# A change to a kernel

A Trainium2 kernel in raw Bass. Each change is traced through the code before it is run; then its result is given, and at the end why.

## The inputs

From the reference program:

~~~python
kernel_name = 'mk_seq_postln_d1_jaxref_r4_5884d6'
~~~

The reference program's inputs, by name, type and shape:

~~~text
L0_attn_x: float32 [4, 2048, 256]
L0_attn_W_in: float32 [256, 1024]
L0_attn_conv_w: float32 [512, 4]
L0_attn_conv_b: float32 [512]
L0_attn_W_x: float32 [512, 48]
L0_attn_W_dt: float32 [16, 512]
L0_attn_b_dt: float32 [512]
L0_attn_A_log: float32 [512, 16]
L0_attn_D: float32 [512]
L0_attn_W_out: float32 [512, 256]
L0_ffn_w_gate: int32 [768, 256]
L0_ffn_w_up: int32 [768, 256]
L0_ffn_w_down: int32 [256, 768]
~~~

## The kernel

This version passes the check below. Parts that the changes do not touch are left out, as marked.

~~~python
from contextlib import ExitStack
import numpy as np
import concourse.bass as bass
from concourse import mybir
F32 = mybir.dt.float32
F32R = mybir.dt.float32r
F16 = mybir.dt.float16
I32 = mybir.dt.int32
ALU = mybir.AluOpType
ACT = mybir.ActivationFunctionType
P = 128
T = 512
TT = T // P
KCONV = 4
HALO = KCONV - 1
LN_EPS = 1e-5
W_SCALE = 1.0 / 127.0
EXP_SET = "natural_log_exp_and_others"
SILU_SET = "silu_and_others"
FILL_AT = {"xin0": (-1, -1), "xin1": (-1, 0), "xin2": (1, 1), "xin3": (4, 4), "yt0": (4,), "yt1": (6,), "yt2": (7,),
           "yt3": (7,), "conv0": (8,), "o0": (12, 12, 12, 13), "conv1": (14,), "o1": (17, 17, 17, 17),
           "o2": (17, 17, 17, 17), "o3": (18, 18, 18, 19), "conv2": (19,), "res0": (21, 21), "conv3": (22,),
           "res1": (24, 25), "res2": (25, 25), "res3": (26, 26), "x1t0": (31,), "x1t1": (31,), "gate0": (34, 34),
           "gate1": (34, 35), "gate2": (37, 37), "gate3": (38, 38), "gate4": (38, 38), "gate5": (38, 38),
           "dtb": (40, 41, 42, 43), "up0": (43, 43), "dt0": (45,), "ct": (46,), "up1": (46, 46), "dt1": (46,),
           "up2": (48, 49), "dt2": (49,), "up3": (50, 50), "up4": (52, 52), "up5": (52, 52), "dt3": (52,),
# ... lines 27 to 29 left out
FRONT = ("xin", "conv", "res", "dtb", "ct", "dt")
# ... lines 31 to 33 left out
F_AT = {name: n for n, name in enumerate(F_FILLS)}
K_AT = {name: n for n, name in enumerate(K_FILLS)}
FILL_BANKS, HT_BANKS = 2, 2
REST = 3
TURN_AT, ADD_AT, WEIGH_AT, BACK_AT = (4, 4, 5, 6), (5, 6, 7), (6,), (9,)
GT = 3
READ_AT = {"conv0": 12, "conv1": 18, "conv2": 22, "conv3": 26, "ct": 48, "down0": 57, "down1": 60, "down2": 60,
           "down3": 62, "dt0": 48, "dt1": 50, "dt2": 52, "dt3": 57, "dtb": 45, "gate0": 37, "gate1": 37, "gate2": 39,
           "gate3": 40, "gate4": 41, "gate5": 41, "o0": 15, "o1": 18, "o2": 18, "o3": 21, "res0": 25, "res1": 27,
           "res2": 29, "res3": 29, "up0": 45, "up1": 48, "up2": 50, "up3": 51, "up4": 52, "up5": 52, "x1t0": 32,
           "x1t1": 33, "xin0": 3, "xin1": 3, "xin2": 5, "xin3": 6, "yt0": 5, "yt1": 6, "yt2": 8, "yt3": 8}
# ... lines 45 to 52 stand in the diff
assert len(FIRST_FILLS) % FIRST_BANKS == 0
STORE_AT = max(BEAT["norm"][1] + 1 - 64, 0)
AHEAD = 2
SILUS = sorted(BEAT[name] for name in ("silu uz", "silu gate"))
SAVE_AT = 3
assert all(b - a > AHEAD + 1 for a, b in zip(SILUS, SILUS[1:]))
def due(names, beat):
    return [name for name in names if READ_AT[name] == beat]
# ... lines 61 to 65 left out
def in_steps(at, beat, first, last):
    return not (first if beat < at else last)
def tiles_due(kind, beat):
    return [n for n, at in enumerate(BEAT[kind]) if at == beat]
def mamba_swiglu(nc, x, x_t, w_in, conv_w, conv_b, w_x, w_dt, b_dt, a_log, d_skip, w_out, w_gate_t, w_up_t,
                 w_down_t, out):
    rows, DM = x.shape
    DI = w_out.shape[0]
    NS = a_log.shape[1]
    R = w_dt.shape[0]
    HID = w_down_t.shape[0]
    SEQ = 2048
    NCH = rows // T
    PER_SEQ = SEQ // T
    KK, DB, HB = DM // P, DI // P, HID // P
# ... lines 81 to 83 left out
    PIECE = 2
# ... lines 85 to 88 left out
    XB, XC = 32, 64
    XD = P
# ... lines 91 to 97 left out
    with ExitStack() as ctx:
# ... lines 99 to 102 left out
        def sem(name):
            return ctx.enter_context(nc.semaphore(name))
# ... lines 105 to 109 left out
        wg_s = sb("wg_s", [P, KK, HID], F32R)
        wu_s = sb("wu_s", [P, KK, HID], F32R)
        wd_s = sb("wd_s", [P, HB, DM])
        convw_s = sb("convw_s", [P, DB, GROUPS])
        convb_s = sb("convb_s", [P, DB])
# ... lines 115 to 118 left out
        ident = sb("ident", [P, P])
        eps_s = sb("eps_s", [P, 1])
        xt_s = sb("xt_s", [P, KK, T])
        xin = sb("xin", [P, DB, HALO + T + HALO])
# ... lines 123 to 126 left out
        du = sb("du", [P, 2, DB, T])
        xd = sb("xd", [XD, T])
        ct = sb("ct", [P, 2, TT, NS])
        brep = sb("brep", [P, 2, PIECE, T])
# ... lines 131 to 134 left out
        acc = sb("acc", [P, 2, REST, DI])
        gt = sb("gt", [P, GT, DI])
        kb = sb("kb", [P, HB, T])
        xr = sb("xr", [P, 2, TT, DM])
        x1t = sb("x1t", [P, 2, KK, T], F32R)
        row_sum, neg_mean, sq = sb("row_sum", [P, 2, TT]), sb("neg_mean", [P, TT]), sb("sq", [P, TT])
        rstd = sb("rstd", [P, TT])
        nmr = sb("nmr", [P, TT])
        da = [bank(f"da{n}") for n in range(2)]
# ... lines 144 to 147 left out
        win_loaded, res_loaded = sem("win_loaded"), sem("res_loaded")
        conv_loaded, w_loaded = sem("conv_loaded"), sem("w_loaded")
        small_loaded = sem("small_loaded")
        ones_set, wdt_zero = sem("ones_set"), sem("wdt_zero")
        ident_zero, ident_ready, tiles_set = sem("ident_zero"), sem("ident_ready"), sem("tiles_set")
        taps_ready, a_exp, a_ready, w_ready = sem("taps_ready"), sem("a_exp"), sem("a_ready"), sem("w_ready")
        da_ready, dbu_ready, h_ready = sem("da_ready"), sem("dbu_ready"), sem("h_ready")
        ht_ready, acc_begun, acc_done = sem("ht_ready"), sem("acc_begun"), sem("acc_done")
        first_turned, gt_ready, gt_back, first_done = (sem(name) for name in
                                                       ("first_turned", "gt_ready", "gt_back", "first_done"))
        carry_saved, zeros_set = sem("carry_saved"), sem("zeros_set")
        first_loaded = [sem(f"first_loaded{m}") for m in range(DB)]
# ... lines 160 to 165 stand in the diff
        b_loaded = [sem(f"b_loaded{n}") for n in range(2)]
        xr_loaded = [sem(f"xr_loaded{n}") for n in range(2)]
        kp_ready, skip_done = sem("kp_ready"), sem("skip_done")
        y_ready, res1_done = sem("y_ready"), sem("res1_done")
        high_cut, high_ready, low_ready = sem("high_cut"), sem("high_ready"), sem("low_ready")
        gate_raw, gate_ready, hid_ready = sem("gate_raw"), sem("gate_ready"), sem("hid_ready")
        res2_done, mean_ready, sq_done = sem("res2_done"), sem("mean_ready"), sem("sq_done")
        rstd_step, nmr_ready, x1_ready = sem("rstd_step"), sem("nmr_ready"), sem("x1_ready")
# ... lines 174 to 180 stand in the diff
        def xt_place(c):
            return kb[:, 0:KK, :] if isinstance(c, int) and c == 1 else xt_s[:, :, :]
        def tap_rows(c, m, rows):
            if isinstance(c, int) and c == 0 and m:
                return (h[rows, 0, :, 0:T], h[rows, 1, :, 0:T], dbu[rows, :, :])[m - 1]
            return xs[rows, :, :]
        def after(eng, semaphore, value):
            if not isinstance(value, int) or value > 0:
                eng.wait_ge(semaphore, value)
        def fill_bank(name):
            return fill_banks[FILLS.index(name) % FILL_BANKS]
        def front_bank(c, name):
            if isinstance(c, int) and c == 0:
                return (fill_banks + ht + [ht_first, y_first])[FIRST_AT[name] % FIRST_BANKS]
            return fill_bank(name)
        def front_filled(c, name):
            if isinstance(c, int) and c == 0:
                return FIRST_AT[name] + 1
            return c * NF + (F_AT[name] + 1)
        def ahead(beat):
            for start in SILUS:
                if start < beat <= start + AHEAD:
# ... lines 203 to 210 stand in the diff
            unit.tensor_tensor(d, d, du[:, par, m, :], ALU.add).then_inc(delta_ready, 1)
            eng.wait_ge(delta_ready, c * DB + m + 1)
            unit.tensor_tensor(du[:, par, m, :], d, u[:, par, m, :], ALU.mult).then_inc(du_ready, 1)
        def steps(step):
            for i in range(NCH):
                step(i, i % 2)
        @block.sync
        def _(sp):
            def load_xt(c):
                sp.dma_start(xt_place(c), xt_v[:, :, bass.ds(c * T, T)]).then_inc(xt_loaded, 16)
            def tokens(flat, start):
                return flat[bass.ds(start, T * DM)].rearrange("(t p d) -> p t d", p=P, t=TT)
            def load_x(c, par):
                sp.dma_start(xr[:, par, :, :], tokens(x_flat, c * (T * DM))).then_inc(xr_loaded[par], 16)
            def store(c, par):
                sp.wait_ge(o_ready, TT * (c + 1))
                sp.dma_start(tokens(out_flat, c * (T * DM)), xr[:, par, :, :]).then_inc(out_stored, 16)
            def shift_xin(c, m):
                if m == 0 or isinstance(c, int) and c == 0:
# ... lines 230 to 236 stand in the diff
                for half in range(2):
                    after(sp, b_loaded[half], 8 * NB * c)
                after(sp, xd_ready, 2 * c + 2)
                sp.dma_start(b_rows, xd[XB:XB + NS, :]).then_inc(b_written, 16)
            def spread_b(c, p, later=0):
                if p == 0:
                    after(sp, b_written, c * 16 + 16 * (later + 1))
                    if later:
                        after(sp, dbu_ready, (c * 8 + (NB - 1)) * (NH // 8))
                else:
                    after(sp, dbu_ready, c * NH + (later * NH + (p - 1) * PIECE * DB))
                sp.dma_start(brep[:, p % 2, :, :],
                             b_rows[p * PIECE:(p + 1) * PIECE, :].partition_broadcast(P))\
                    .then_inc(b_loaded[p % 2], 16)
            load_xt(0)
            w_in_v = w_in.rearrange("(k p) n -> p k n", p=P)
            sp.dma_start(win_s[:, :, 0:DI], w_in_v[:, :, 0:DI]).then_inc(win_loaded, 16)
            sp.dma_start(convw_s[:, :, :], conv_w.rearrange("p (m g) -> p m g", m=DB)).then_inc(conv_loaded, 16)
            sp.dma_start(convb_s[:, :], conv_b).then_inc(conv_loaded, 16)
            sp.dma_start(win_s[:, :, DI:2 * DI], w_in_v[:, :, DI:2 * DI]).then_inc(res_loaded, 16)
            w_x_v = w_x.rearrange("(m p) n -> p m n", p=P)
            sp.dma_start(wx_s[:, :, 0:R], w_x_v[:, :, 0:R]).then_inc(small_loaded, 16)
            sp.dma_start(wx_s[:, :, XB:XB + NS], w_x_v[:, :, R:R + NS]).then_inc(small_loaded, 16)
            sp.dma_start(wx_s[:, :, XC:XC + NS], w_x_v[:, :, R + NS:R + 2 * NS]).then_inc(small_loaded, 16)
            sp.wait_ge(wdt_zero, 1)
            sp.dma_start(wdt_s[0:R, :], w_dt).then_inc(small_loaded, 16)
            sp.dma_start(wdt_s[R:R + 1, :], b_dt.rearrange("(a n) -> a n", a=1)).then_inc(small_loaded, 16)
            sp.dma_start(a_s[:, :, :], a_log.rearrange("(m p) n -> p m n", p=P)).then_inc(small_loaded, 16)
# ... lines 265 to 279 stand in the diff
                + [(max(READ_AT[f"xin{m}"] - 1, FILL_AT[f"conv{m - 1}"][-1] + 1 if m else 0), ("xin", m))
                   for m in range(DB)]
                + [(STORE_AT, ("store", 0)), (STORE_AT + 6, ("load x", 0))]
                + [(max(FILL_AT["xin3"][-1], FILL_AT["res3"][-1]) + 1, ("xt", 0)),
                   (max(READ_AT["dtb"], PIECE * DB * (NB - 2) + 1), ("write b", 0))])]
            def step(i, par):
                first, last = [isinstance(i, int) and i == c for c in (0, NCH - 1)]
                for kind, n in SP_ORDER:
                    if kind == "b":
                        spread_b(i, n)
                    elif kind == "next b" and not last:
                        spread_b(i, n, 1)
                    elif kind == "xin" and not last:
                        shift_xin(i + 1, n)
                    elif kind == "write b" and not last:
                        write_b(i + 1)
                    elif kind == "store" and not (isinstance(i, int) and i < 2):
                        store(i - 2, par)
                    elif kind == "load x" and not (isinstance(i, int) and i < 2):
                        sp.wait_ge(out_stored, 16 * (i - 1))
                        load_x(i, par)
                    elif kind == "xt" and not (isinstance(i, int) and i + 2 >= NCH):
                        after(sp, fp_ready, (i + 1) * NF + max(F_AT[name] for name in ("xin3", "res3")) + 1)
# ... lines 303 to 305 left out
            for t in range(TT):
                sp.wait_ge(o_ready, TT * (NCH - 1) + t + 1)
                sp.dma_start(out[(NCH - 1) * T + t * P:(NCH - 1) * T + (t + 1) * P, :], xr[:, (NCH - 1) % 2, t, :])\
                    .then_inc(out_stored, 16)
            sp.wait_ge(xt_loaded, 16 * NCH)
            sp.wait_ge(out_stored, 16 * (NCH - 1) + 16 * TT)
            sp.wait_ge(b_written, 16 * NCH)
        @block.tensor
        def _(pe):
# ... lines 315 to 330 left out
            def wait_bank(i, name):
# ... lines 332 to 337 left out
                while True:
                    n -= FILL_BANKS
                    if n < 0:
                        n = max(k for k in range(len(FILLS)) if (k - n) % FILL_BANKS == 0)
                        back_by += 1
                        if isinstance(i, int) and i - back_by < -1:
# ... lines 344 to 346 left out
                    if isinstance(i, int) and not 0 <= i + later < NCH or not front and seen:
# ... lines 348 to 353 left out
            def in_proj(c, name, m, k):
# ... lines 355 to 357 left out
                mm = nc.tensor.matmul(front_bank(c, name)[:, :], win_s[:, k, m * P:(m + 1) * P], xt_place(c)[:, k, :],
                                      start=(k == 0), stop=(k == KK - 1))
                if k == KK - 1:
                    mm.then_inc(fp_ready, 1)
            def conv(c, name, m):
                if isinstance(c, int) and c == 0:
                    pe.wait_ge(first_loaded[m], 16 * KCONV)
                else:
                    if m + 1 < DB:
                        pe.wait_ge(xin_ready, c * (DB + 1) + (m + 3))
                    pe.wait_ge(xs_loaded, 16 * KCONV * DB * (c - 1) + 16 * KCONV * (m + 1))
                wait_bank(c - 1, name)
                for g in range(GROUPS):
                    mm = nc.tensor.matmul(front_bank(c, name)[g * GROUP:(g + 1) * GROUP, :], taps[:, m, g, :],
# ... lines 372 to 379 stand in the diff
                if m == DB - 1:
                    mm.then_inc(fp_ready, 1)
            def turn_c(c):
                pe.wait_ge(xd_ready, 2 * c + 2)
                wait_bank(c - 1, "ct")
                for t in range(TT):
                    mm = nc.tensor.transpose(front_bank(c, "ct")[:, t * NS:(t + 1) * NS],
                                             xd[XC:XC + NS, t * P:(t + 1) * P], ident[XC:XC + NS, XC:XC + NS])
                mm.then_inc(fp_ready, 1)
            def dt_proj(c, name, m):
                pe.wait_ge(xd_ready, 2 * c + 2)
                wait_bank(c - 1, name)
                nc.tensor.matmul(front_bank(c, name)[:, :], wdt_s[:, m * P:(m + 1) * P], xd[:, :],
                                 start=True, stop=True).then_inc(fp_ready, 1)
            def turn_sum(c, name, par, m):
                pe.wait_ge(acc_done, (c + 1) * NSUM)
                wait_bank(c + 1, name)
                for t in range(REST):
                    mm = nc.tensor.transpose(fill_bank(name)[:, t * P:(t + 1) * P],
                                             acc[:, par, t, m * P:(m + 1) * P], ident[:, :])
                mm.then_inc(kp_ready, 1)
            def out_proj(c, name, t, m):
# ... lines 402 to 404 left out
                mm = nc.tensor.matmul(fill_bank(name)[:, 0:DM], kb[:, m, t * P:(t + 1) * P], wout_s[:, m, :],
# ... lines 406 to 408 left out
            def turn_x1(c, name, par, k):
                pe.wait_ge(x1_ready, (c + 1) * TT)
# ... lines 411 to 415 left out
            def hidden(c, name, w, n, k):
                if k == 0:
                    pe.wait_ge(high_ready, (c + 1) * KK)
                    pe.wait_ge(low_ready, (c + 1) * KK)
# ... lines 420 to 470 left out
            def turn(bank, n, t):
                for m in range(DB):
                    mm = nc.tensor.transpose(bank[:, m * P:(m + 1) * P], h[:, n % 2, m, t * P:(t + 1) * P], ident[:, :])
                return mm
            def turn_first(i, n):
                pe.wait_ge(h_ready, i * NH + (n + 1) * DB)
                after(pe, gt_ready, i * NS + n)
                turn(ht_first, n, 0).then_inc(first_turned, 1)
            def turn_rest(i, n, t):
# ... lines 480 to 484 left out
                else:
                    after(pe, acc_done, i * NSUM + (before if before < 0 else before - REST) + 1)
                turn(ht[q % HT_BANKS], n, t).then_inc(ht_ready, 1)
            def turn_back(i, n):
                if n == 0:
                    after(pe, first_done, i * DB)
                pe.wait_ge(gt_ready, i * NS + n + 1)
                for m in range(DB):
                    mm = nc.tensor.matmul(y_first[:, m * P:(m + 1) * P], lhsT=gt[:, (i * NS + n) % GT, m * P:(m + 1) * P],
                                          rhs=ident[:, :], is_transpose=True, start=(n == 0 and m == 0),
                                          stop=(n == NS - 1 and m == DB - 1), skip_group_check=True)
                mm.then_inc(gt_back, 1)
            def turns(i, beat, first, last):
                for t, at in enumerate(TURN_AT):
                    due_now = state_due(at, i, beat)
                    if due_now is not None and in_steps(at, beat, first, last):
                        if t:
                            turn_rest(*due_now, t)
                        else:
                            turn_first(*due_now)
# ... lines 505 to 538 stand in the diff
                    if not (isinstance(i, int) and i + 2 >= NCH):
                        fill_ahead(i, beat)
            steps(step)
            for beat in range(NH):
                turns(NCH, beat, False, True)
                fill(NCH, (NCH - 1) % 2, beat, False, True)
        @block.scalar
        def _(act):
            def copy(dst, src):
                return nc.scalar.activation(dst, src, ACT.Copy)
            def front(c, par, beat):
                if beat == 0:
                    start = T + (HALO if c % PER_SEQ == 0 else 0)
                    after(act, xin_ready, c * (DB + 1))
                    copy(xin[:, :, 0:HALO], xin[:, :, start:start + HALO]).then_inc(xin_ready, 1)
                read_front(c, par, due(F_FILLS, beat))
            def read_front(c, par, names):
                for name in names:
                    m = int(name[-1]) if name[-1].isdigit() else 0
                    b = front_bank(c, name)
                    act.wait_ge(fp_ready, front_filled(c, name))
                    if name[:3] == "xin":
# ... lines 561 to 566 stand in the diff
                        after(act, skip_done, (c - 2) * DB + m + 1)
                        nc.scalar.activation(u[:, par, m, :], b[:, :], ACT.Identity,
                                             bias=convb_s[:, m:m + 1]).then_inc(conv_raw, 1)
                    elif name == "dtb":
                        after(act, b_written, 16 * c)
                        nc.scalar.activation(xd[:, :], b[0:XD, :], ACT.Identity, bias=ones_row[:, 0:1])\
                            .then_inc(xd_ready, 2)
                    elif name == "ct":
                        copy(ct[:, par, :, :], b[:, 0:TT * NS].rearrange("p (t n) -> p t n", n=NS))\
                            .then_inc(ct_ready, 1)
# ... lines 577 to 600 stand in the diff
                    act.wait_ge(nmr_ready, 2 * c + 1)
                elif isinstance(c, int):
                    after(act, nmr_ready, 2 * c)
                nc.scalar.activation(neg_mean[:, :], row_sum[:, which, :], ACT.Copy, scale=-1.0 / DM)\
                    .then_inc(mean_ready, 1)
            def reciprocal_std(c, par, which):
                if which:
                    act.wait_ge(x1_ready, TT * (c + 1))
                elif isinstance(c, int):
                    after(act, o_ready, TT * c)
                act.wait_ge(mean_ready, 2 * c + which + 1)
                for t in range(TT):
                    nc.scalar.activation(squares[:, t, :], xr[:, par, t, :], ACT.Square, bias=neg_mean[:, t:t + 1],
                                         accum_out=sq[:, t:t + 1]).then_inc(sq_done, 1)
                act.wait_ge(sq_done, TT * (2 * c + which + 1))
                nc.scalar.activation(rstd[:, :], sq[:, :], ACT.Ln, bias=eps_s[:, 0:1], scale=1.0 / DM)\
# ... lines 617 to 619 left out
            def normalise(c, par, which, done):
                act.wait_ge(nmr_ready, 2 * c + which + 1)
                for t in range(TT):
                    nc.scalar.activation(xr[:, par, t, :], xr[:, par, t, :], ACT.Identity, bias=nmr[:, t:t + 1],
                                         scale=rstd[:, t:t + 1]).then_inc(done, 1)
            def back(c, par, beat):
                alone = isinstance(c, int) and c == NCH - 1
                for name in due(K_FILLS, beat):
                    n = int(name[-1])
                    b = fill_bank(name)
                    if name[:3] == "x1t":
                        act.wait_ge(kp_ready, c * NK + K_AT[name] + 1)
                        copy(high16(n), b[:, :]).then_inc(high_cut, 1)
                        act.wait_ge(high_cut, c * KK + n + 1)
# ... lines 634 to 642 left out
            def tile_norm(c, par, which, t):
                k = which * TT + t
                if which:
                    act.wait_ge(x1_ready, TT * (c + 1))
                else:
                    act.wait_ge(o_ready, TT * c)
# ... lines 649 to 651 left out
                act.wait_ge(sq_done, TT * 2 * c + k + 1)
# ... lines 653 to 666 left out
            def exp(i, par, beat):
                n, m = beat // DB, beat % DB
                if n == 0:
                    act.wait_ge(delta_ready, i * DB + m + 1)
                slot = ahead(beat)
                if slot is None:
                    dst, used = da[beat % 2], beat - 2
                    while ahead(used) is not None:
                        used -= 2
                else:
                    dst = da_ahead[:, slot, :]
                    window = SILUS.index(beat - slot - 1)
                    used = (SILUS[window - 1] - (0 if window else NH)) + 1 + slot
                after(act, h_ready, i * NH + used + 1)
                nc.scalar.activation(dst[:, :], delta[:, par, m, :], ACT.Exp, scale=a_s[:, m, n:n + 1])\
                    .then_inc(da_ready, 1)
            def weigh(i, par, n):
# ... lines 684 to 686 left out
                after(act, gt_back, i * NS + n + 1 - GT)
                nc.scalar.activation(gt[:, (i * NS + n) % GT, :], ht_first[:, :], ACT.Copy, scale=ct[:, par, 0, n:n + 1])\
                    .then_inc(gt_ready, 1)
            def begin_sum(i, par, k):
                act.wait_ge(ct_ready, i + 1)
                act.wait_ge(ht_ready, i * NREST + k + 1)
                nc.scalar.activation(acc[:, par, k, :], ht[k % HT_BANKS][:, :], ACT.Copy, scale=ct[:, par, 1 + k, 0:1])\
                    .then_inc(acc_begun, 1)
            def sums(i, par, beat, first, last):
                due_now = state_due(WEIGH_AT[0], i, beat)
                if due_now is not None and in_steps(WEIGH_AT[0], beat, first, last):
                    c, n = due_now
                    weigh(c, par if beat >= WEIGH_AT[0] else 1 - par, n)
                for k in range(REST):
                    if beat == ADD_AT[k] and not last:
                        begin_sum(i, par, k)
            nc.scalar.preload_act_table_set(SILU_SET)
# ... lines 704 to 725 stand in the diff
                    if not first:
                        back(i - 1, 1 - par, beat)
                    if not last:
                        front(i + 1, 1 - par, beat)
# ... lines 730 to 739 stand in the diff
                    nc.scalar.preload_act_table_set(SILU_SET)
                sums(NCH, NCH % 2, beat, False, True)
                norms(NCH - 2, NCH % 2, NH + beat)
                back(NCH - 1, (NCH - 1) % 2, beat)
                if beat == READ_AT["gate5"]:
                    nc.scalar.preload_act_table_set(EXP_SET)
        @block.gpsimd
        def _(pool):
            nc.gpsimd.memset(ident[:, :], 0.0).then_inc(ident_zero, 1)
            pool.wait_ge(ident_zero, 1)
            nc.gpsimd.affine_select(out=ident[:, :], in_=ident[:, :], compare_op=ALU.not_equal, fill=1.0, base=0,
                                    pattern=[[-1, P]], channel_multiplier=1).then_inc(ident_ready, 1)
            def gate_y(c, par, m):
                if m == 0:
                    pool.wait_ge(z_ready, c + 1)
                pool.wait_ge(first_done, c * DB + m + 1)
                pool.wait_ge(skip_done, c * DB + m + 1)
                nc.gpsimd.tensor_tensor(kb[:, m, :], kb[:, m, :], z[:, par, m, :], ALU.mult).then_inc(y_ready, 1)
            def times_b(i, par, beat):
# ... lines 759 to 761 left out
                if n % PIECE == 0 and m == 0:
                    piece = n // PIECE
                    pool.wait_ge(b_loaded[piece % 2], 8 * NB * i + 16 * (piece // 2 + 1))
                after(pool, h_ready, i * NH + beat + 1 - DBU)
                nc.gpsimd.tensor_tensor(dbu[:, beat % DBU, :], du[:, par, m, :],
                                        brep[:, n // PIECE % 2, n % PIECE, :], ALU.mult).then_inc(dbu_ready, 1)
            def shift(c, which):
                pool.wait_ge(mean_ready, 2 * c + which + 1)
                pool.wait_ge(rstd_step, 2 * (2 * c + which + 1))
                nc.gpsimd.tensor_tensor(nmr[:, :], neg_mean[:, :], rstd[:, :], ALU.mult).then_inc(nmr_ready, 1)
# ... lines 772 to 775 left out
            def step(i, par):
                first, last = [isinstance(i, int) and i == c for c in (0, NCH - 1)]
# ... lines 778 to 800 left out
        def _(dve):
# ... lines 802 to 808 left out
            def skip(par, m, times, y, done):
                nc.vector.scalar_tensor_tensor(out=kb[:, m, times], in0=u[:, par, m, times], scalar=d_s[:, m:m + 1],
                                               in1=y, op0=ALU.mult, op1=ALU.add).then_inc(done, 1)
# ... lines 812 to 814 left out
            def back(c, par, beat):
# ... lines 816 to 818 left out
                for name in due(K_FILLS, beat):
                    n, m = K_AT[name], int(name[-1])
                    if name[:2] == "yt":
# ... lines 822 to 825 left out
                        if alone:
                            dve.wait_ge(z_ready, c + 1)
# ... lines 828 to 850 left out
                for k in tiles_due("x1 low", beat):
                    dve.wait_ge(high_cut, c * KK + k + 1)
                    nc.vector.tensor_tensor(x1t[:, 1, k, :], fill_bank(f"x1t{k}")[:, :], high16(k), ALU.subtract)\
                        .then_inc(low_ready, 1)
            def tile_shift(c, which, t):
                k = which * TT + t
                dve.wait_ge((res1_done, res2_done)[which], (c + which) * TT + t + 1)
                dve.wait_ge(nmr_ready, 2 * c + (TT if which else 0))
# ... lines 859 to 864 left out
            def scan(i, beat):
# ... lines 866 to 872 left out
                nc.vector.tensor_tensor_scan(h[:, n % 2, m, 0:T], da[beat % 2][:, :] if slot is None
                                             else da_ahead[:, slot, :], dbu[:, beat % DBU, :],
                                             carry[:, n, m:m + 1], ALU.mult, ALU.add).then_inc(h_ready, 1)
            def sum_states(i, par, n, k):
# ... lines 877 to 884 left out
                nc.vector.scalar_tensor_tensor(out=acc[:, par, k, :], in0=ht[q % HT_BANKS][:, :],
                                               scalar=ct[:, par, 1 + k, n:n + 1], in1=acc[:, par, k, :],
                                               op0=ALU.mult, op1=ALU.add).then_inc(acc_done, 1)
            def sums(i, par, beat, first, last):
                for k, at in enumerate(ADD_AT):
                    due_now = state_due(at, i, beat)
                    if due_now is not None and in_steps(at, beat, first, last):
# ... lines 892 to 894 left out
            nc.vector.memset(carry[:, :, :], 0.0).then_inc(tiles_set, 1)
            nc.vector.memset(xin[:, :, T:T + 2 * HALO], 0.0).then_inc(tiles_set, 1)
            nc.vector.memset(wx_s[:, :, R:XB], 0.0).then_inc(tiles_set, 1)
            nc.vector.memset(wx_s[:, :, XB + NS:XC], 0.0)
            nc.vector.memset(wx_s[:, :, XC + NS:XD], 0.0).then_inc(tiles_set, 1)
            nc.vector.memset(ones_row[:, :], 0.0).then_inc(ones_set, 1)
            dve.wait_ge(ones_set, 1)
            nc.vector.memset(ones_row[0:XB, :], 1.0).then_inc(ones_set, 1)
# ... lines 903 to 905 left out
            nc.vector.memset(eps_s[:, :], LN_EPS).then_inc(tiles_set, 1)
            nc.vector.memset(row_sum[:, :, :], 0.0).then_inc(res2_done, TT)
            dve.wait_ge(res2_done, TT)
            dve.wait_ge(tiles_set, 5)
            dve.wait_ge(ident_ready, 1)
            dve.wait_ge(conv_loaded, 32)
            nc.vector.tensor_reduce(eye[:, :], ident[:, :].rearrange("p (j k) -> p j k", k=KCONV), mybir.AxisListType.X,
                                    ALU.add).then_inc(eye_ready, 1)
            dve.wait_ge(eye_ready, 1)
            for m in range(DB):
# ... lines 916 to 934 stand in the diff
            steps(step)
            for beat in range(NH):
                sums(NCH, NCH % 2, beat, False, True)
                back(NCH - 1, (NCH - 1) % 2, beat)
def groups_apart(w):
    xin, res = w[:, :w.shape[1] // 2], w[:, w.shape[1] // 2:]
    xin = xin.reshape(w.shape[0], -1, KCONV, P // KCONV).swapaxes(2, 3).reshape(xin.shape)
    return np.concatenate([xin, res], axis=1)
def taps_first(w):
    group = P // KCONV
    return w.reshape(-1, group, KCONV).transpose(1, 2, 0).reshape(P, -1)
# ... lines 946 to 970 left out
~~~

## The check

Each version is built for the chip and then run in the instruction-level simulator with its race detector on. The run must end, and the outputs must be finite and agree with the reference within bounds. A version can fail by a data race, a semaphore race, a deadlock, NaN or inf, wrong values, a read of memory that it has not written, or a refusal by the build. The simulator fills memory that was never written with NaN and refuses most reads of bytes that still belong to an earlier tile.

## Change 1, to the kernel above

~~~diff
--- before.py
+++ after.py
@@ -45,8 +45,9 @@
 BEAT = {"gate y": [8, 10, 12, 14], "times u": [54, 55, 59, 61], "x1 low": [33, 33], "mean": [23, 64],
         "rstd": [24, 64], "shift": [26, 65], "norm": [27, 68], "silu uz": 31, "silu gate": 43,
         "first skip": [6, 6, 8, 8]}
-FIRST_FILLS = ["xin0", "xin1", "xin2", "xin3", "conv0", "res0", "conv1", "res1", "conv2", "res2", "conv3", "res3",
-               "dtb", "dt0", "dt1", "dt2", "dt3", "ct"]
+FIRST_FILLS = ["xin0", "xin1", "xin2", "xin3", "conv0", "conv1", "conv2", "conv3", "dtb", "dt0", "dt1", "dt2", "dt3",
+               "ct", "res0", "res1", "res2", "res3"]
+WARM = 20
 FIRST_AT = {name: n for n, name in enumerate(FIRST_FILLS)}
 FIRST_BANKS = FILL_BANKS + HT_BANKS + 2
 assert sorted(FIRST_FILLS) == sorted(F_FILLS)
@@ -160,6 +161,7 @@
         eye_ready, xs_loaded = sem("eye_ready"), sem("xs_loaded")
         xt_loaded, fp_ready, xin_ready = sem("xt_loaded"), sem("fp_ready"), sem("xin_ready")
         res_raw, conv_raw, u_ready, z_ready = sem("res_raw"), sem("conv_raw"), sem("u_ready"), sem("z_ready")
+        first_b_ready, rows_set = sem("first_b_ready"), sem("rows_set")
         xd_ready, ct_ready, softplus_step = sem("xd_ready"), sem("ct_ready"), sem("softplus_step")
         relu_ready = sem("relu_ready")
         delta_ready, du_ready, b_written = sem("delta_ready"), sem("du_ready"), sem("b_written")
@@ -174,7 +176,10 @@
         o_ready, out_stored = sem("o_ready"), sem("out_stored")
         block = ctx.enter_context(nc.Block())
         def integers(n):
-            return acc[:, n, :, :].rearrange("p t d -> p (t d)")[:, 0:KK * HID].rearrange("p (k n) -> p k n", k=KK)
+            flat = (kb[:, KK:KK + 3, :].rearrange("p n t -> p (n t)"), z[:, 1, :, :].rearrange("p m t -> p (m t)"))[n]
+            return flat[:, 0:KK * HID].rearrange("p (k n) -> p k n", k=KK)
+        def row_of_b(n):
+            return acc[:, 0, n, 0:P]
         def high16(k):
             return kb[:, HB - KK + k, :].bitcast(F16)[:, 0:T]
         squares = kb[:, HB - 1, :].bitcast(mybir.dt.bfloat16).rearrange("p (t d) -> p t d", t=TT)
@@ -203,8 +208,10 @@
                     return beat - start - 1
             return None
         def times_u(eng, unit, c, par, m):
-            if m == 0:
-                eng.wait_ge(u_ready, c + 1)
+            if isinstance(c, int) and c == 0:
+                eng.wait_ge(conv_raw, m + 1)
+            elif m == 0:
+                eng.wait_ge(u_ready, c)
             d = delta[:, par, m, :]
             eng.wait_ge(relu_ready, c * DB + m + 1)
             eng.wait_ge(softplus_step, (c * DB + m + 1) * 3)
@@ -230,7 +237,7 @@
                     sp.wait_ge(xin_ready, c * (DB + 1) + (m + 2))
                 else:
                     sp.wait_ge(fp_ready, c * NF + (F_AT[f"conv{m - 1}"] + 1))
-                for k in range(KCONV):
+                for k in range(0, KCONV, 2 if isinstance(c, int) and c == 0 else 1):
                     sp.dma_start(tap_rows(c, m, slice(k, P, KCONV)), xin[:, m, k:k + T])\
                         .then_inc(first_loaded[m] if isinstance(c, int) and c == 0 else xs_loaded, 16)
             def write_b(c):
@@ -265,15 +272,15 @@
             sp.dma_start(d_s[:, :], d_skip).then_inc(small_loaded, 16)
             for m in range(DB):
                 shift_xin(0, m)
+            write_b(0)
+            sp.wait_ge(b_written, 16)
+            spread_b(0, 1)
             sp.dma_start(wout_s[:, :, :], w_out.rearrange("(m p) n -> p m n", p=P)).then_inc(w_loaded, 16)
             for tile, w in ((integers(0), w_gate_t), (integers(1), w_up_t), (wd_s[:, :, :], w_down_t)):
                 sp.dma_start(tile.bitcast(I32), w.rearrange("(k p) n -> p k n", p=P)).then_inc(w_loaded, 16)
             load_xt(1)
             load_x(0, 0)
             load_x(1, 1)
-            write_b(0)
-            spread_b(0, 0)
-            spread_b(0, 1)
             SP_ORDER = [kind for _, kind in sorted(
                 [(PIECE * DB * (p - 1), ("b", p)) for p in range(2, NB)]
                 + [(NH - PIECE * DB + PIECE * DB * p, ("next b", p)) for p in range(2)]
@@ -372,8 +379,11 @@
                                           tap_rows(c, m, slice(0, P))[:, g, :], start=True, stop=True)
                 mm.then_inc(fp_ready, 1)
             def dt_b(c, par, m):
+                if isinstance(c, int) and c == 0:
+                    pe.wait_ge(conv_raw, m + 1)
+                elif m == 0:
+                    pe.wait_ge(u_ready, c)
                 if m == 0:
-                    pe.wait_ge(u_ready, c + 1)
                     wait_bank(c - 1, "dtb")
                 mm = nc.tensor.matmul(front_bank(c, "dtb")[0:XD, :], wx_s[:, m, :], u[:, par, m, :],
                                       start=(m == 0), stop=(m == DB - 1))
@@ -505,34 +515,48 @@
                 due_now = state_due(BACK_AT[0], i, beat)
                 if due_now is not None and in_steps(BACK_AT[0], beat, first, last):
                     turn_back(*due_now)
+            def first_b(n):
+                nc.tensor.matmul(da[n][:, :], row_of_b(n), xd[:, :],
+                                 start=True, stop=True).then_inc(first_b_ready, 1)
+            pe.wait_ge(ident_ready, 1)
+            for n in range(WARM):
+                nc.tensor.transpose(da[1][:, n % TT * P:(n % TT + 1) * P], ident[:, :], ident[:, :])
             pe.wait_ge(win_loaded, 16)
-            pe.wait_ge(ident_ready, 1)
             for m in range(DB):
                 for k in range(KK):
                     in_proj(0, f"xin{m}", m, k)
             pe.wait_ge(taps_ready, DB * GROUPS)
+            pe.wait_ge(rows_set, PIECE)
+            pe.wait_ge(small_loaded, 16 * 7)
+            pe.wait_ge(tiles_set, 5)
+            conv(0, "conv0", 0)
+            for m in range(1, DB):
+                conv(0, f"conv{m}", m)
+                dt_b(0, 0, m - 1)
+            dt_b(0, 0, DB - 1)
+            dt_proj(0, "dt0", 0)
+            for n in range(PIECE):
+                first_b(n)
+            for m in range(1, DB):
+                dt_proj(0, f"dt{m}", m)
+            turn_c(0)
             pe.wait_ge(res_loaded, 16)
             for m in range(DB):
-                conv(0, f"conv{m}", m)
+                if m == 0:
+                    pe.wait_ge(relu_ready, DB)
                 for k in range(KK):
                     in_proj(0, f"res{m}", DB + m, k)
-            pe.wait_ge(small_loaded, 16 * 7)
-            pe.wait_ge(tiles_set, 5)
-            for m in range(DB):
-                dt_b(0, 0, m)
-            for m in range(DB):
-                dt_proj(0, f"dt{m}", m)
-            turn_c(0)
             for n, name in enumerate(FIRST_FILLS[-FIRST_BANKS:]):
                 if n == FILL_BANKS:
                     for beat in range(NH):
                         fill_ahead(-1, beat)
                 s, _, count = taken[name]
                 pe.wait_ge(s, count)
-            pe.wait_ge(w_loaded, 16 * 4)
-            pe.wait_ge(w_ready, 3)
             def step(i, par):
                 first, last = [isinstance(i, int) and i == c for c in (0, NCH - 1)]
+                if isinstance(i, int) and i == 1:
+                    pe.wait_ge(w_loaded, 16 * 4)
+                    pe.wait_ge(w_ready, 3)
                 for beat in range(NH):
                     turns(i, beat, first, False)
                     fill(i, 1 - par, beat, not last, not first)
@@ -561,6 +585,8 @@
                         act.wait_ge(xin_ready, c * (DB + 1) + 1)
                         copy(xin[:, m, HALO:HALO + T], b[:, :]).then_inc(xin_ready, 1)
                     elif name[:3] == "res":
+                        if isinstance(c, int) and c == 1 and m == 0:
+                            act.wait_ge(w_ready, 2)
                         after(act, y_ready, (c - 2) * DB + m + 1)
                         copy(z[:, par, m, :], b[:, :]).then_inc(res_raw, 1)
                     elif name[:4] == "conv":
@@ -577,24 +603,23 @@
                     else:
                         d = delta[:, par, m, :]
                         done = (c * DB + m) * 3
-                        nc.scalar.activation(du[:, par, m, :], b[:, :], ACT.Relu).then_inc(relu_ready, 1)
+                        if not (isinstance(c, int) and c == 0):
+                            nc.scalar.activation(du[:, par, m, :], b[:, :], ACT.Relu).then_inc(relu_ready, 1)
                         nc.scalar.activation(d, b[:, :], ACT.Abs).then_inc(softplus_step, 1)
                         act.wait_ge(softplus_step, done + 1)
                         nc.scalar.activation(d, d, ACT.Exp, scale=-1.0).then_inc(softplus_step, 1)
                         act.wait_ge(softplus_step, done + 2)
                         nc.scalar.activation(d, d, ACT.Ln, bias=1.0).then_inc(softplus_step, 1)
             def silu_uz(c, par):
-                nc.scalar.preload_act_table_set(SILU_SET)
                 act.wait_ge(conv_raw, (c + 1) * DB)
                 nc.scalar.activation(u[:, par, :, :], u[:, par, :, :], ACT.Silu).then_inc(u_ready, 1)
+                silu_z(c, par)
+            def silu_z(c, par):
                 act.wait_ge(res_raw, (c + 1) * DB)
                 nc.scalar.activation(z[:, par, :, :], z[:, par, :, :], ACT.Silu).then_inc(z_ready, 1)
-                nc.scalar.preload_act_table_set(EXP_SET)
             def silu_g(c):
-                nc.scalar.preload_act_table_set(SILU_SET)
                 act.wait_ge(gate_raw, (c + 1) * HB)
                 nc.scalar.activation(kb[:, :, :], kb[:, :, :], ACT.Silu).then_inc(gate_ready, 1)
-                nc.scalar.preload_act_table_set(EXP_SET)
             def minus_mean(c, which):
                 act.wait_ge((res1_done, res2_done)[which], (c + which + 1) * TT)
                 if which:
@@ -704,22 +729,32 @@
             act.wait_ge(conv_loaded, 32)
             act.wait_ge(tiles_set, 5)
             copy(xin[:, :, 0:HALO], xin[:, :, T:T + HALO]).then_inc(xin_ready, 1)
-            read_front(0, 0, FIRST_FILLS[:FIRST_AT["conv3"] + 1])
-            act.wait_ge(conv_raw, DB)
-            nc.scalar.activation(u[:, 0, :, :], u[:, 0, :, :], ACT.Silu).then_inc(u_ready, 1)
-            read_front(0, 0, ["res3"])
-            act.wait_ge(res_raw, DB)
-            nc.scalar.activation(z[:, 0, :, :], z[:, 0, :, :], ACT.Silu).then_inc(z_ready, 1)
+            for m in range(DB):
+                read_front(0, 0, [f"xin{m}"])
+                act.wait_ge(xin_ready, m + 2)
+                for k in range(1, KCONV, 2):
+                    act.dma_start(tap_rows(0, m, slice(k, P, KCONV)), xin[:, m, k:k + T]).then_inc(first_loaded[m], 16)
+            for m in range(DB):
+                act.wait_ge(fp_ready, front_filled(0, f"conv{m}"))
+                nc.scalar.activation(u[:, 0, m, :], front_bank(0, f"conv{m}")[:, :], ACT.Silu,
+                                     bias=convb_s[:, m:m + 1]).then_inc(conv_raw, 1)
             nc.scalar.preload_act_table_set(EXP_SET)
             act.wait_ge(small_loaded, 16 * 7)
             nc.scalar.activation(a_s[:, :, :], a_s[:, :, :], ACT.Exp).then_inc(a_exp, 1)
-            read_front(0, 0, FIRST_FILLS[FIRST_AT["res3"] + 1:])
+            read_front(0, 0, ["dtb", "dt0", "dt1"])
             act.wait_ge(a_ready, 1)
+            act.wait_ge(b_loaded[0], 16)
+            exp(0, 0, 0)
+            read_front(0, 0, ["dt2"])
+            exp(0, 0, 1)
+            read_front(0, 0, ["dt3"])
             def step(i, par):
                 first, last = [isinstance(i, int) and i == c for c in (0, NCH - 1)]
                 for beat in range(NH):
-                    if ahead(beat) is None:
+                    if ahead(beat) is None and not (first and beat < 2):
                         exp(i, par, beat)
+                    if first and beat == 3:
+                        read_front(0, 0, ["ct", "res0", "res1", "res2", "res3"])
                     sums(i, par, beat, first, False)
                     if not (isinstance(i, int) and i < 2):
                         norms(i - 2, par, NH + beat)
@@ -730,10 +765,16 @@
                     if beat in SILUS:
                         for b in range(beat + 1, beat + 1 + AHEAD):
                             exp(i, par, b)
+                        nc.scalar.preload_act_table_set(SILU_SET)
                     if beat == BEAT["silu uz"] and not last:
                         silu_uz(i + 1, 1 - par)
-                    if beat == BEAT["silu gate"] and not first:
-                        silu_g(i - 1)
+                    if beat == BEAT["silu gate"]:
+                        if first:
+                            silu_z(0, 0)
+                        else:
+                            silu_g(i - 1)
+                    if beat in SILUS:
+                        nc.scalar.preload_act_table_set(EXP_SET)
             steps(step)
             for beat in range(NH):
                 if beat == READ_AT["gate0"]:
@@ -916,19 +957,39 @@
                 for g in range(GROUPS):
                     nc.vector.tensor_scalar(taps[:, m, g, :], eye[:, :], convw_s[:, m, g:g + 1], None, ALU.mult)\
                         .then_inc(taps_ready, 1)
-            dve.wait_ge(w_loaded, 16 * 4)
-            for n, w in enumerate((wg_s, wu_s)):
-                nc.vector.tensor_copy(w[:, :, :], integers(n).bitcast(I32)).then_inc(w_ready, 1)
-            nc.vector.tensor_scalar(wd_s[:, :, :], wd_s[:, :, :].bitcast(I32), W_SCALE, None, ALU.mult)\
-                .then_inc(w_ready, 1)
+            for n in range(PIECE):
+                nc.vector.tensor_copy(row_of_b(n), ident[:, XB + n:XB + n + 1].broadcast_to([P, P])).then_inc(rows_set, 1)
+            def first_relu(m):
+                name = f"dt{m}"
+                dve.wait_ge(fp_ready, front_filled(0, name))
+                nc.vector.tensor_scalar(du[:, 0, m, :], front_bank(0, name)[:, :], 0.0, None, ALU.max)\
+                    .then_inc(relu_ready, 1)
+            def cast(n):
+                if n == 0:
+                    dve.wait_ge(w_loaded, 16 * 4)
+                if n < 2:
+                    nc.vector.tensor_copy((wg_s, wu_s)[n][:, :, :], integers(n).bitcast(I32)).then_inc(w_ready, 1)
+                else:
+                    nc.vector.tensor_scalar(wd_s[:, :, :], wd_s[:, :, :].bitcast(I32), W_SCALE, None, ALU.mult)\
+                        .then_inc(w_ready, 1)
             dve.wait_ge(a_exp, 1)
             nc.vector.tensor_scalar(a_s[:, :, :], a_s[:, :, :], -1.0, None, ALU.mult).then_inc(a_ready, 1)
-            for m in range(DB):
-                times_u(dve, nc.vector, 0, 0, m)
+            first_relu(0)
+            for n in range(PIECE):
+                dve.wait_ge(first_b_ready, n + 1)
+                nc.vector.tensor_copy(brep[:, 0, n, :], da[n][:, :]).then_inc(b_loaded[0], 8)
+            first_relu(1)
+            times_u(dve, nc.vector, 0, 0, 0)
+            for m in range(2, DB):
+                first_relu(m)
             def step(i, par):
                 first = isinstance(i, int) and i == 0
                 for beat in range(NH):
+                    if first and beat + 1 < DB:
+                        times_u(dve, nc.vector, 0, 0, beat + 1)
                     scan(i, beat)
+                    if first and beat % 4 == 0 and 2 <= beat // 4 < 5:
+                        cast(beat // 4 - 2)
                     sums(i, par, beat, first, False)
                     if not first:
                         back(i - 1, 1 - par, beat)
~~~

### Trace

1. The hunks in order.
   - `FIRST_FILLS` is reordered (18 names over 6 banks) and `WARM = 20` is added.
   - New semaphores `first_b_ready`, `rows_set`.
   - `integers` moves from `acc` to `kb[:, KK:KK+3]` and `z[:, 1]`. `row_of_b` lies in `acc[:, 0, n, 0:P]`.
   - `times_u` and `dt_b` wait on `conv_raw` for chunk 0, else on `u_ready` at c.
   - SP issues taps 0 and 2 for chunk 0. `write_b(0)` and `spread_b(0, 1)` come earlier, `spread_b(0, 0)` goes.
   - PE: warm transposes into `da[1]`, `first_b` into `da[n]`, new order, weight waits moved to step 1.
   - ACT: `res0` of chunk 1 waits on `w_ready`; no Relu for chunk 0; tap DMAs; direct Silu of `conv`; exps 0 and 1 early; `ct` and `res*` read at beat 3; `silu_z(0)` at beat 43; table loads moved.
   - DVE: rows, `first_relu`, copies into `brep`, casts at beats 8, 12, 16, `times_u` within beats 0 to 2.

2. Banks for chunk 0, by `FIRST_AT % 6`: xin0..3 in 0..3, conv0..3 in 4, 5, 0, 1, dtb 2, dt0..3 in 3, 4, 5, 0, ct 1, res0..3 in 2..5. PE's `fp_ready` order is xin, conv0..3, dtb (its last `dt_b` follows conv3), dt0..3, ct, res. It matches `front_filled`; `first_b` increments another semaphore. Interleaved `dt_b` accumulates alone in bank 2 while conv2 and conv3 use 0 and 1, so no group clears another's bits. The `wait_bank` internals and `taken` are left out.

3. Taps. Does `first_loaded[m]` reach 64? SP issues k = 0, 2 and ACT k = 1, 3, each +16: 64 = `16 * KCONV`. Both wait for `xin_ready` at m + 2, made of one halo copy plus m + 1 copies. The mixed issuers do no harm, since conv waits only for the full sum. A later ACT overwrite of `xin` follows `fp_ready` of the convs, which follow the loads.

4. `dt_b(0, 0, m)` waits `conv_raw` m + 1, incremented by the Silu that writes `u[:, 0, m]`. Chunk 1 is the first to increment `u_ready`, and `eng.wait_ge(u_ready, c)` asks 1 there. `silu_uz(1)` waits for `conv_raw` 8 = 4 + 4. The printed users of `u_ready` agree.

5. `first_b`. Column XB + n of `ident` broadcast gives lhsT[k, p] = 1 only at k = XB + n, so the product is xd row XB + n on all partitions, just as the removed broadcast of `b_rows` 0 and 1. Rows are written before `rows_set` 2, which PE awaits; `xd` is complete through `pe.wait_ge(xd_ready, 2)` in `dt_proj(0, "dt0", 0)`. All four `xd` row groups are written, and dt_proj already contracts over them. DVE copies with +8 each, 16 in all, which both Pool and ACT ask. ACT writes `da[0]` in `exp(0, 0, 0)` only after that 16, so both copies are done. The warm transposes in `da[1]` precede `first_b` on PE, and matmuls complete in order.

6. Could another increment of `b_loaded[0]` meet those waits? Piece 2 is sent after `dbu_ready` 8, which needs Pool past its wait and scans fed by ACT's exps, hence ACT past its own. Later totals remain 64 per half for NB = 8, as `8 * NB * c` asks. SP waits `b_written` 16 explicitly before `spread_b(0, 1)`.

7. Deadlock at the start? ACT reads dtb, dt0, dt1, then needs `b_loaded[0]`. Past `a_exp`, which ACT raises before it reads dtb, DVE needs only dt0 and `first_b`, both independent of ACT after xd. DVE then takes relu 1, `times_u` 0 (softplus 3 is done), relu 2 and 3. PE reaches dt3 through conv banks already read by the Silus. ACT's exp 0 takes `delta_ready` 1; dt2 follows; exp 1 takes `delta_ready` 2 from DVE's beat 0; dt3 follows; DVE's beats 1 and 2 give 3 and 4 for exps 2 and 3. At beat 3 ACT reads ct and res. PE holds its turns until then, but no scan before beat 8 reuses a half of `h`. No cycle.

8. Weights. With KK = 2 and HB = 6 (names x1t0..1, gate0..5), HID = 768, so `integers` needs 1536 words: three kb rows of 512, and z[:, 1] has 2048. Rows 2..4 miss `xt_place(1)` (rows 0..1). kb is otherwise first written in step 1. z[:, 1] is first written by `res0` of chunk 1, at beat 25, behind `act.wait_ge(w_ready, 2)`; the second cast stands at DVE beat 12. PE uses the weights from step 1, behind `w_ready` 3. The dtype of z stands in lines left out.

9. `acc[:, 0, n]`: `begin_sum` overwrites it after `ht_ready`, a PE increment later than `first_b`. Ordered.

10. z. `silu_uz(1)` at beat 31 raises `z_ready` to 1 before `silu_z(0)` at beat 43. Can `gate_y(0)` pass `z_ready` 1 and read raw z? It also waits `first_done`, which needs `gt_back` of n = 15, which needs ACT's `weigh` at beat 60 + 6, that is step 1 beat 6, after `silu_z(0)` on ACT's FIFO. The real edge is `first_done`; this closes. Chunk 1's counts come out at 2.

11. Relu on DVE. Before reusing dt banks, `res0` waits `relu_ready` 4, so no PE write meets a DVE read. `times_u` waits both `relu_ready` and the third softplus step, so du and delta are complete. ACT's own `relu_ready` increments start with chunk 1, behind PE's wait.

12. Are `first_relu(m)` and ACT's Abs ordered on the same bank? Both wait only for the same `fp_ready` count and both read the dt bank. Nothing orders them. The Trainium skill's PSUM page says VectorE and ScalarE reading one bank and quadrant together raise a collision on silicon. As memory accesses they are two reads, which change nothing; a detector of conflicting accesses would be silent, one that models read pairs per bank would report. The printed code does not settle which.

13. Tables. The preload of `SILU_SET` comes after the ahead exps and `EXP_SET` returns after the Silus, in every step. At the start Silu on conv precedes `EXP_SET`, and all softplus Exp/Ln follow it.

14. Weighing. Counts, banks and lifetimes close. The remaining risk is the read pair of step 12, then the hidden z dtype and hidden waits. The riskiest reused place, z[:, 1], is closed by `act.wait_ge(w_ready, 2)`. A pass is the likelier forecast, with a bank conflict the first alternative.

Verdict before the run: it passes the check (chance of passing: 70 in 100).

### Result

The version failed with a data race.

~~~text
PsumBankConflict: PSUM bank conflict (core 0): Activation READ(ht1) and the earlier DVE READ(ht1) both use PSUM bank 3, partitions 0-31, and nothing orders them: the earlier instruction is DVE instruction #32 and engine Activation is only synchronized with DVE instructions through #30.
Prior Instruction I-20793 : DVE TensorScalarPtr wait:S[fp_ready]>=10 out=[dt.float32@du_set:[[4096, 128], [1, 512]]] in=[dt.float32@ht1_set:[[512, 128], [1, 512]], 0] op0=AluOpType.max reverse0=False op1=AluOpType.bypass reverse1=False apply_transpose=False is_tensor_scalar_addr=False is_scalar_tensor_tensor=False is_tensor_tensor_scan=False negate_second_output=False  update:S[relu_ready]++1
Current Instruction I-12436 : ACT Activation wait:S[fp_ready]>=10 out=[dt.float32@delta_set:[[4096, 128], [1, 512]]] in=[dt.float32@ht1_set:[[512, 128], [1, 512]], 0, 1, 0] func=ActivationFunctionType.Abs  update:S[softplus_step]++1
~~~

## Trying a fix

Step 12 found this fault. Bank 3 (`ht1`) holds `dt0`: the DVE max is `first_relu(0)`, the Activation read is `Abs`, and both wait only for `fp_ready` 10. `dt1`, `dt2` and `dt3` share the slip, so chunk 0's `Abs` must wait for `relu_ready` m + 1.

~~~diff
--- before.py
+++ after.py
@@ -604,5 +604,7 @@
                         d = delta[:, par, m, :]
                         done = (c * DB + m) * 3
-                        if not (isinstance(c, int) and c == 0):
+                        if isinstance(c, int) and c == 0:
+                            act.wait_ge(relu_ready, m + 1)
+                        else:
                             nc.scalar.activation(du[:, par, m, :], b[:, :], ACT.Relu).then_inc(relu_ready, 1)
                         nc.scalar.activation(d, b[:, :], ACT.Abs).then_inc(softplus_step, 1)
~~~

Each chunk 0 `Abs` now follows the DVE read of its bank, for all four dt banks. The new risk is a cycle: relus 0 and 1 need only PE, and relus 2 and 3 follow `times_u` 0, whose softplus steps ACT finishes with `dt0`; so none forms. Counts are unchanged, and ACT's later `relu_ready` increments follow its waits. A fault in left-out lines, such as `wait_bank` or the dtype of `z`, may still have been hidden. Chance of passing: 80 in 100.

The patched version passed the check.

The run confirms that `relu_ready` m + 1 before `Abs` orders the read pairs and closes no cycle under the check; it was not run on a chip. The patch cures the fault and gives up Relu and `Abs` of one tile overlapping. The forecast's "relus 0 and 1 need only PE" is false: `dve.wait_ge(a_exp, 1)` precedes both; ACT raises `a_exp` before it reads `dtb`, so this closes no cycle. That `dt3` shares the slip is also false: ACT reads `dt3` after `exp(0, 0, 1)`, which waits for `delta_ready` 2, and DVE raises that in `times_u(dve, nc.vector, 0, 0, 1)`, after `first_relu(3)` on its in-order queue. Only `dt0`, `dt1` and `dt2` needed the new wait. By the printed code a `softplus_step` wait in `first_relu` for m = 0 to 2 would also serve.

## Why change 1 failed

Two engines on one PSUM bank and quadrant need an order, reads against reads included; the Trainium skill's PSUM page says so. In the passing kernel both reads were ScalarE instructions on one in-order queue.

A chip would be harmed when the reads overlap, which the shared wait invites: the page measured status 1004 and mostly wrong read data for this pairing.

The trace in hindsight. Step 12 found the exact pair and said "Nothing orders them", which holds for `dt0`, `dt1` and `dt2` but not for `dt3`, whose reads `delta_ready` 2 orders. It then left the outcome open with "a detector of conflicting accesses would be silent" and "The printed code does not settle which". The check counts the PSUM bank conflict of two reads as a data race, and the PSUM page that the step cited says that such reads collide, so the missing wait was reason enough to forecast a failure. Step 14 then ranked a missing order on every schedule below a pass.

Step 11 is true for what it covers, a PE write against a DVE read.

Step 10 also miscounts: `weigh` for n = 15 at 60 + 6 = 66 falls, with 64 beats a step, at step 1 beat 2, not beat 6. Its conclusion stands, since beat 43 of step 0 is earlier. The patched version passed, so the check found no second fault.

To carry over. When a change puts two accesses to one PSUM bank and quadrant on different engines, check that something orders the two accesses themselves, directly or through a chain of waits and in-order queues. A common wait on the producer does not order them, and two reads still conflict.
